# Group-norm statistics summed by four quadrant matmuls into four PSUM banks, in place of a masked spread and one matmul

A Trainium2 kernel in raw Bass, reviewed for correctness before it was run.

## The reference

~~~python
import numpy as np
import jax
import jax.numpy as jnp
def _softmax(x, axis=-1):
    return jax.nn.softmax(x, axis=axis)
def _gelu(x):
    return jax.nn.gelu(x, approximate=True)
def _silu(x):
    return jax.nn.silu(x)
def _sigmoid(x):
    return jax.nn.sigmoid(x)
def _layernorm(x, axis=-1, eps=1e-05):
    m = jnp.mean(x, axis=axis, keepdims=True)
    v = jnp.var(x, axis=axis, keepdims=True)
    return (x - m) / jnp.sqrt(v + eps)
def _scatter_add(tgt, idx, src, axis=0):
    return tgt.at[idx].add(src)
def _segment_sum(src, seg, n):
    return jax.ops.segment_sum(src, seg, n)
kernel_name = 'mk_conv_preact_d1_conv_nchw128_r4_0f927a'
def setup_inputs(seed: int=0):
    np.random.seed(seed)
    _w = jnp.asarray
    def _rec_inputs():
        import jax
        import jax.numpy as jnp
        _gk = jax.random.key(seed)
        x = -0.0003929 + 0.9999 * jax.random.normal(jax.random.fold_in(_gk, 1), (2, 32, 64, 64), jnp.float32)
        return x
    x = _rec_inputs()
    def _L0_conv_setup():
        import jax, jax.numpy as jnp
        import numpy as np
        from jax import lax
        BN_EPS = 0.001
        BN_S = float(1.0 / np.sqrt(1.0 + BN_EPS))
        DN = ('NCHW', 'OIHW', 'NCHW')
        def conv3(x, w, stride):
            return lax.conv_general_dilated(x, w, (stride, stride), [(1, 1), (1, 1)], dimension_numbers=DN)
        def conv1x1(x, w, stride):
            return lax.conv_general_dilated(x, w, (stride, stride), [(0, 0), (0, 0)], dimension_numbers=DN)
        def deconv2(x, w):
            n, c, h, wd = x.shape
            y = jnp.einsum('nchw,cokl->nohkwl', x, w)
            return y.reshape(n, w.shape[1], 2 * h, 2 * wd)
        def basic_block(x, w1, w2, stride=1, ds=None):
            out = jax.nn.relu(conv3(x, w1, stride) * BN_S)
            out = conv3(out, w2, 1) * BN_S
            identity = conv1x1(x, ds, stride) * BN_S if ds is not None else x
            return jax.nn.relu(out + identity)
        key = jax.random.key(seed)
        ks = jax.random.split(key, 18)
        D = 32
        w33 = lambda k: jax.random.normal(k, (D, D, 3, 3), jnp.float32) * 0.04
        w11 = lambda k: jax.random.normal(k, (D, D, 1, 1), jnp.float32) * 0.12
        wT = lambda k: jax.random.normal(k, (D, D, 2, 2), jnp.float32) * 0.06
        return {'x': jax.random.normal(ks[0], (2, D, 64, 64), jnp.float32), 'e0b0c1': w33(ks[1]), 'e0b0c2': w33(ks[2]), 'e0b1c1': w33(ks[3]), 'e0b1c2': w33(ks[4]), 'e1b0c1': w33(ks[5]), 'e1b0c2': w33(ks[6]), 'e1b0ds': w11(ks[7]), 'e1b1c1': w33(ks[8]), 'e1b1c2': w33(ks[9]), 'e2b0c1': w33(ks[10]), 'e2b0c2': w33(ks[11]), 'e2b0ds': w11(ks[12]), 'e2b1c1': w33(ks[13]), 'e2b1c2': w33(ks[14]), 'dec0w': wT(ks[15]), 'dec1w': wT(ks[16])}
    _L0_conv_all = _L0_conv_setup()
    _L0_conv_in = {k: v for k, v in _L0_conv_all.items() if k in ('e0b0c1', 'e0b0c2', 'e0b1c1', 'e0b1c2', 'e1b0c1', 'e1b0c2', 'e1b0ds', 'e1b1c1', 'e1b1c2', 'e2b0c1', 'e2b0c2', 'e2b0ds', 'e2b1c1', 'e2b1c2', 'dec0w', 'dec1w')}
    del _L0_conv_all
    return {'x': x, 'L0_conv_e0b0c1': _L0_conv_in['e0b0c1'], 'L0_conv_e0b0c2': _L0_conv_in['e0b0c2'], 'L0_conv_e0b1c1': _L0_conv_in['e0b1c1'], 'L0_conv_e0b1c2': _L0_conv_in['e0b1c2'], 'L0_conv_e1b0c1': _L0_conv_in['e1b0c1'], 'L0_conv_e1b0c2': _L0_conv_in['e1b0c2'], 'L0_conv_e1b0ds': _L0_conv_in['e1b0ds'], 'L0_conv_e1b1c1': _L0_conv_in['e1b1c1'], 'L0_conv_e1b1c2': _L0_conv_in['e1b1c2'], 'L0_conv_e2b0c1': _L0_conv_in['e2b0c1'], 'L0_conv_e2b0c2': _L0_conv_in['e2b0c2'], 'L0_conv_e2b0ds': _L0_conv_in['e2b0ds'], 'L0_conv_e2b1c1': _L0_conv_in['e2b1c1'], 'L0_conv_e2b1c2': _L0_conv_in['e2b1c2'], 'L0_conv_dec0w': _L0_conv_in['dec0w'], 'L0_conv_dec1w': _L0_conv_in['dec1w']}
def reference(x, L0_conv_e0b0c1, L0_conv_e0b0c2, L0_conv_e0b1c1, L0_conv_e0b1c2, L0_conv_e1b0c1, L0_conv_e1b0c2, L0_conv_e1b0ds, L0_conv_e1b1c1, L0_conv_e1b1c2, L0_conv_e2b0c1, L0_conv_e2b0c2, L0_conv_e2b0ds, L0_conv_e2b1c1, L0_conv_e2b1c2, L0_conv_dec0w, L0_conv_dec1w):
    import jax
    import jax.numpy as jnp
    def _L0_conv_ref(x, e0b0c1, e0b0c2, e0b1c1, e0b1c2, e1b0c1, e1b0c2, e1b0ds, e1b1c1, e1b1c2, e2b0c1, e2b0c2, e2b0ds, e2b1c1, e2b1c2, dec0w, dec1w):
        import jax, jax.numpy as jnp
        import numpy as np
        from jax import lax
        BN_EPS = 0.001
        BN_S = float(1.0 / np.sqrt(1.0 + BN_EPS))
        DN = ('NCHW', 'OIHW', 'NCHW')
        def conv3(x, w, stride):
            return lax.conv_general_dilated(x, w, (stride, stride), [(1, 1), (1, 1)], dimension_numbers=DN)
        def conv1x1(x, w, stride):
            return lax.conv_general_dilated(x, w, (stride, stride), [(0, 0), (0, 0)], dimension_numbers=DN)
        def deconv2(x, w):
            n, c, h, wd = x.shape
            y = jnp.einsum('nchw,cokl->nohkwl', x, w)
            return y.reshape(n, w.shape[1], 2 * h, 2 * wd)
        def basic_block(x, w1, w2, stride=1, ds=None):
            out = jax.nn.relu(conv3(x, w1, stride) * BN_S)
            out = conv3(out, w2, 1) * BN_S
            identity = conv1x1(x, ds, stride) * BN_S if ds is not None else x
            return jax.nn.relu(out + identity)
        x = basic_block(x, e0b0c1, e0b0c2)
        x = basic_block(x, e0b1c1, e0b1c2)
        f0 = x
        x = basic_block(x, e1b0c1, e1b0c2, stride=2, ds=e1b0ds)
        x = basic_block(x, e1b1c1, e1b1c2)
        f1 = x
        x = basic_block(x, e2b0c1, e2b0c2, stride=2, ds=e2b0ds)
        x = basic_block(x, e2b1c1, e2b1c2)
        x = (jax.nn.relu(deconv2(x, dec0w) * BN_S) + f1) * BN_S
        x = (jax.nn.relu(deconv2(x, dec1w) * BN_S) + f0) * BN_S
        return x
    def _gn(v, G=32, eps=1e-05):
        B_, C_, H_, W_ = v.shape
        g = v.reshape(B_, G, C_ // G, H_, W_)
        m = jnp.mean(g, axis=(2, 3, 4), keepdims=True)
        s = jnp.var(g, axis=(2, 3, 4), keepdims=True)
        return ((g - m) / jnp.sqrt(s + eps)).reshape(v.shape)
    def _ln_c(v, eps=1e-06):
        m = jnp.mean(v, axis=1, keepdims=True)
        s = jnp.var(v, axis=1, keepdims=True)
        return (v - m) / jnp.sqrt(s + eps)
    def _ln_t(v, eps=1e-05):
        m = jnp.mean(v, axis=-1, keepdims=True)
        s = jnp.var(v, axis=-1, keepdims=True)
        return (v - m) / jnp.sqrt(s + eps)
    def _to_tokens(v):
        B_, C_, H_, W_ = v.shape
        return v.reshape(B_, C_, H_ * W_).transpose(0, 2, 1)
    def _from_tokens(t, like):
        B_, C_, H_, W_ = like.shape
        return t.transpose(0, 2, 1).reshape(B_, C_, H_, W_)
    x = x + _L0_conv_ref(_gn(x), L0_conv_e0b0c1, L0_conv_e0b0c2, L0_conv_e0b1c1, L0_conv_e0b1c2, L0_conv_e1b0c1, L0_conv_e1b0c2, L0_conv_e1b0ds, L0_conv_e1b1c1, L0_conv_e1b1c2, L0_conv_e2b0c1, L0_conv_e2b0c2, L0_conv_e2b0ds, L0_conv_e2b1c1, L0_conv_e2b1c2, L0_conv_dec0w, L0_conv_dec1w)
    return x
_drawn_inputs = setup_inputs
def setup_inputs(seed=0):
    import zlib
    import numpy as np
    out = dict(_drawn_inputs(seed))
    spreads = {}
    factors = {'L0_conv_e1b0c1': 3.184,
     'L0_conv_e1b0c2': 2.812,
     'L0_conv_e1b1c1': 4.951,
     'L0_conv_e1b1c2': 4.057,
     'L0_conv_e2b0c1': 8.0,
     'L0_conv_e2b0c2': 8.0,
     'L0_conv_e2b0ds': 8.0,
     'L0_conv_e2b1c1': 8.0,
     'L0_conv_e2b1c2': 8.0,
     'L0_conv_dec0w': 7.486}
    for name, (base, spread) in spreads.items():
        noise = np.random.default_rng([zlib.crc32(name.encode()), seed]).standard_normal(out[name].shape)
        drawn = base * np.exp(spread * noise) if base else spread * noise
        out[name] = jnp.asarray(drawn.astype(out[name].dtype))
    for name, factor in factors.items():
        out[name] = (out[name] * factor).astype(out[name].dtype)
    return out
~~~

## The kernel before

This version passed the check below.

Parts that the change does not touch are left out, as marked.

~~~python
from contextlib import ExitStack
from concourse import mybir
F32 = mybir.dt.float32
F32R = mybir.dt.float32r
BF16 = mybir.dt.bfloat16
ACT = mybir.ActivationFunctionType
ALU = mybir.AluOpType
IMAGES, CH, SIDE = 2, 32, 64
P = 4 * CH
BLOCKS = [SIDE // 2, SIDE // 4, SIDE // 8]
ODD_ROWS = [b + 1 for b in BLOCKS]
ODD_COLS = [b + 1 for b in BLOCKS]
FLAT_PITCH = BLOCKS[0] + 1
FLAT = (BLOCKS[0] + 2) * FLAT_PITCH + 2
ODD0_PITCH = BLOCKS[0] + 1
PITCH = [b + 1 for b in BLOCKS]
MAP = [(b + 2) * (b + 1) + 2 for b in BLOCKS]
RUN = [(b + 1) * (b + 1) + 1 for b in BLOCKS]
EVEN_RUN = [b * (b + 1) for b in BLOCKS]
EARLY_RUN = 8 * PITCH[1]
BN_SCALE = float(1.0 / (1.0 + 0.001) ** 0.5)
GN_EPS = 1e-5
BANK = 512
BANKS = 8
STATS = 6
STATS_ROWS = [(0, 10), (10, 12), (22, 10)]
VALUES = STATS * len(STATS_ROWS)
NORM_ROWS = [(0, 12), (12, 20)]
LOW_ROWS = [(12, 11), (23, 9)]
WARM_UP = [22, 14]
FILL = 2
EARLY = 3
DEC0_BANKS = [4, 5, 6, 7]
BY_ACT = {3, 7}
STORES = [(0, 1), (1, 1), (3, 2), (5, 3)]
STORED_BY_ACT = 2
RAW_SLOTS = 4
RELU_SLOTS = 4
WEIGHTS = [
    ("e0b0c1", 4, 1.0), ("e0b0c2", 4, BN_SCALE ** 2), ("e0b1c1", 4, BN_SCALE), ("e0b1c2", 4, BN_SCALE),
    ("e1b0c1", 7, BN_SCALE), ("e1b0c2", 4, BN_SCALE), ("e1b0ds", 1, BN_SCALE),
    ("e1b1c1", 4, BN_SCALE), ("e1b1c2", 4, BN_SCALE),
    ("e2b0c1", 7, BN_SCALE), ("e2b0c2", 4, BN_SCALE), ("e2b0ds", 1, BN_SCALE),
    ("e2b1c1", 4, BN_SCALE), ("e2b1c2", 4, BN_SCALE),
    ("dec0w", 4, BN_SCALE), ("dec1w", 4, BN_SCALE ** 3),
]
STAGE_NAMES = [w[0] for w in WEIGHTS if not w[0].endswith("ds")]
STAGE = {name: s for s, name in enumerate(STAGE_NAMES)}
W_INDEX = {name: k for k, (name, _, _) in enumerate(WEIGHTS)}
def in_parts(k):
    return not WEIGHTS[k][0].startswith("e2") and WEIGHTS[k][0] != "dec0w"
WHOLE = [(1, 1), (1, 2), (2, 1), (2, 2), (0, 0)]
SIDES = [(0, 0, 2 * CH, 2 * CH, (0, 1)), (0, 2 * CH, 2 * CH, 2 * CH, (0, 2)),
         (1, 0, CH, CH, (1, 0)), (1, CH, 3 * CH, CH, (1, 0)),
         (1, 2 * CH, CH, CH, (2, 0)), (1, 3 * CH, 3 * CH, CH, (2, 0))]
SIDES_BY_ACT = {(1, 0): 2, (1, 1): 2, (2, 0): 3, (2, 1): 2}
class Stage:
    def __init__(self, name, kind, level, rows, residual=None, shortcut=None):
        self.name, self.kind, self.level, self.rows = name, kind, level, rows
        self.residual, self.shortcut = residual, shortcut
        self.together = level == 2 or kind in ("dec0", "dec1")
        self.direct = level > 0
        self.from_bank = self.direct and kind == "even"
        self.whole = name == "e1b1c2" or level == 2
        if kind in ("dec0", "dec1"):
            self.total = 2 if kind == "dec0" else 8
            return
        self.total = ODD_ROWS[level] if kind in ("odd", "down") else BLOCKS[level]
STAGES = [
# ... lines 70 to 84 left out
RELU_WIDTH = STAGES[0].rows * ODD_COLS[0] + 1
# ... lines 86 to 95 left out
PIECES = cut_pieces()
# ... lines 97 to 109 left out
def build(nc, x, consts, weights, out):
    ctx = ExitStack()
    with ctx:
        def sb(name, shape, dt=F32):
            return ctx.enter_context(nc.sbuf_tensor(name, shape, dt))
        def sem(name):
            return ctx.enter_context(nc.semaphore(name))
        x_sb = sb("x_sb", [P, IMAGES, 32, 32])
        normed = sb("normed", [P, IMAGES, 32, 32])
        block0 = sb("block0", [P, IMAGES, 32, 32])
        skip0 = sb("skip0", [P, 8, IMAGES, 2, 8, 8])
        skip1 = sb("skip1", [P, 2, 2, 2, IMAGES, 8, 8], F32R)
        result = sb("result", [P, 8, IMAGES * 2 * 64])
        split0 = sb("split0", [P, 2, IMAGES, 2, 2, MAP[1]], F32R)
        planes2 = sb("planes2", [P, IMAGES, 2, 2, MAP[2]])
        odd0 = sb("odd0", [P, 2, IMAGES, ODD_ROWS[0], ODD0_PITCH], F32R)
        flat1 = odd0[:].rearrange("p h i r c -> p (h i r c)")[:, 0:2 * IMAGES * MAP[1]].rearrange(
            "p (h i n) -> p h i n", h=2, i=IMAGES)
        flat2 = sb("flat2", [P, IMAGES, MAP[2]])
        odd2 = sb("odd2", [P, IMAGES, RUN[2]])
        corner2 = sb("corner2", [P, IMAGES, EVEN_RUN[2]])
        sides2 = sb("sides2", [P, 2, IMAGES, RUN[2]])
        last2 = sb("last2", [P, IMAGES, EVEN_RUN[2]])
        odd1_size, corner1_size = 2 * IMAGES * RUN[1], 2 * IMAGES * EVEN_RUN[1]
        shared = sb("shared", [P, 3 * odd1_size + corner1_size], F32R)
        flat0 = shared[:, 0:2 * IMAGES * FLAT].rearrange("p (h i n) -> p h i n", h=2, i=IMAGES)
        sides_1 = shared[:, 0:4 * IMAGES * RUN[1]].rearrange("p (s h i n) -> p s h i n", s=2, h=2, i=IMAGES)
        odd1 = shared[:, 2 * odd1_size:3 * odd1_size].rearrange("p (h i n) -> p h i n", h=2, i=IMAGES)
        corner1 = shared[:, 3 * odd1_size:3 * odd1_size + corner1_size].rearrange(
            "p (h i n) -> p h i n", h=2, i=IMAGES)
        odd = [odd0[:, :, :, :, 0:ODD_COLS[0]], odd1]
        up = shared[:, 3 * odd1_size:3 * odd1_size + 4 * 256].rearrange("p (h q n) -> p h q n", h=2, q=2)
        inside = [sb("inside0", [P, 1, ODD_ROWS[0] * PITCH[0]])] + \
            [sb(f"inside{v}", [P, v, RUN[v]]) for v in (1, 2)]
        zeros = sb("zeros", [P, BANK // 2], BF16)
        relu = sb("relu", [P, RELU_SLOTS, RELU_WIDTH])
        raw = sb("raw", [P, RAW_SLOTS, max(m for _, m, _ in WEIGHTS), P])
        w_sb = [sb(f"w_{n}", [P, 2, m, P], F32R) if in_parts(k) else sb(f"w_{n}", [P, 1, m, P])
                for k, (n, m, _) in enumerate(WEIGHTS)]
        same_channel = sb("same_channel", [P, P])
        quad_mask = sb("quad_mask", [P, 4])[:]
        eye_r = sb("eye_r", [P, P], F32R)
        stats = sb("stats", [P, IMAGES, VALUES])
        moments = sb("moments", [P, IMAGES, 2])
        eps4 = sb("eps4", [P, 2])
        scratch = sb("scratch", [P, IMAGES, 8])
        psum = ctx.enter_context(nc.psum_tensor("psum", [P, BANKS, BANK], F32))
        const_loaded = sem("const_loaded")
        eye_loaded = sem("eye_loaded")
        x_loaded = [[sem(f"x_loaded{i}_{h}") for h in range(len(STATS_ROWS))] for i in range(IMAGES)]
        w_loaded = [sem(f"w_loaded_{n}") for n, _, _ in WEIGHTS]
        zeros_set = sem("zeros_set")
        eye_ready = sem("eye_ready")
        ground_set = sem("ground_set")
        norm_step = sem("norm_step")
        stats_spread = sem("stats_spread")
        stats_summed = sem("stats_summed")
        moments_ready = sem("moments_ready")
        deviation = sem("deviation")
        scale_ready = sem("scale_ready")
        norm_ready = sem("norm_ready")
        norm_hi_first = sem("norm_hi_first")
        norm_hi = sem("norm_hi")
        norm_lo_first = sem("norm_lo_first")
        norm_lo = sem("norm_lo")
        w_hi = sem("w_hi")
        w_lo_first = sem("w_lo_first")
        w_lo = sem("w_lo")
        summed = sem("summed")
        relu_ready = sem("relu_ready")
        hi_ready = sem("hi_ready")
        lo_ready = sem("lo_ready")
        lo_kept = sem("lo_kept")
        hi_direct = sem("hi_direct")
        lo_direct = sem("lo_direct")
        map_ready = sem("map_ready")
        dec0_summed = sem("dec0_summed")
        up_hi = sem("up_hi")
        up_lo = sem("up_lo")
        last_summed = sem("last_summed")
        corner_by_dve = sem("corner_by_dve")
        sides_by_act = sem("sides_by_act")
        sides_by_dve = sem("sides_by_dve")
        corner_ready = sem("corner_ready")
        skip1_hi = sem("skip1_hi")
        skip1_ready = sem("skip1_ready")
        skip0_scaled = sem("skip0_scaled")
        skip0_added = sem("skip0_added")
        skip0_ready = sem("skip0_ready")
        result_relu = sem("result_relu")
        result_added = sem("result_added")
        result_ready = sem("result_ready")
        stored = sem("stored")
        def wait_w_lo(engine, k):
# ... lines 204 to 255 left out
        def bank_of(piece):
            return psum[:, piece.index % BANKS, :]
        def run_of(piece):
            stage = STAGES[piece.stage]
# ... lines 260 to 282 left out
                return flat_inside(half, piece.images, piece.row, piece.rows)
            return odd[1][:, half, piece.images[0]]
        def dec0_sums(row):
            return psum[:, DEC0_BANKS[2 * row]:DEC0_BANKS[2 * row] + 2, 0:128]
        def up_half(half, row):
            return up[:, half, row].rearrange("p (j n) -> p j n", j=2)
        def last_bank(n):
            return psum[:, n, 0:256]
        def skip0_of(n):
            return skip0[:, n].rearrange("p i j a b -> p (i j a b)")
        def side_copy(level, image, copy, run=None):
            side, to, start, count, (sy, sx) = copy
            run = (0, RUN[level]) if run is None else run
            first = sy // 2 * PITCH[level] + sx // 2
            if level == 2:
                return sides2[to:to + count, side, image], planes2[start:start + count, image, sy % 2, sx % 2,
                                                                   first:first + RUN[2]]
            source = split0[start:start + count, :, image, sy % 2, sx % 2, first + run[0]:first + run[1]]
            return sides_1[to:to + count, side, :, image, run[0]:run[1]], source.bitcast(F32)
        def corner_copy(level, image, q):
            first = PITCH[level] + 1
            if level == 2:
                return corner2[CH * q:CH * q + CH, image], planes2[0:CH, image, q // 2, q % 2,
                                                                   first:first + EVEN_RUN[2]]
            source = split0[0:CH, :, image, q // 2, q % 2, first:first + EVEN_RUN[1]]
            return corner1[CH * q:CH * q + CH, :, image], source.bitcast(F32)
        def skip1_source(i, j):
            first = PITCH[2] + 1
            lines = planes2[:, :, i, j, first:first + EVEN_RUN[2]]
            return lines.rearrange("p i (r c) -> p i r c", c=PITCH[2])[:, :, :, 0:BLOCKS[2]]
        def source_of_level(level, image):
            return last_piece(STAGE["e0b1c2" if level == 1 else "e1b1c2"], [image], BLOCKS[level - 1] - 1)
        LEVEL0 = [p for p in PIECES if STAGES[p.stage].level == 0 and STAGES[p.stage].kind != "dec1"]
        LAST = [p for p in PIECES if STAGES[p.stage].kind == "dec1"]
        LEVEL2 = {STAGES[p.stage].name: p for p in PIECES if STAGES[p.stage].level == 2}
        DEC0 = [p for p in PIECES if STAGES[p.stage].kind == "dec0"]
        spare = result[:].rearrange("p n c -> p (n c)")
        eye = spare[:, 4 * P:5 * P]
        spread = spare[:, 5 * P:5 * P + IMAGES * 4 * VALUES].rearrange("p (i q s) -> p i q s", i=IMAGES, q=4)
        block = ctx.enter_context(nc.Block())
        @block.sync
        def _(sp):
            def load_x(image):
                for n, (row, rows) in enumerate(STATS_ROWS):
                    sp.dma_start(x_sb[:, image, row:row + rows, :],
                                 x[:, image, row:row + rows, :]).then_inc(x_loaded[image][n], 16)
            load_x(0)
            sp.dma_start(same_channel[:], consts[:, 0:P]).then_inc(const_loaded, 16)
            for k, (name, products, _) in enumerate(WEIGHTS):
                if k >= RAW_SLOTS:
                    wait_raw_free(sp, k - RAW_SLOTS)
                sp.dma_start(raw[:, k % RAW_SLOTS, 0:products, :], weights[k][:]).then_inc(w_loaded[k], 16)
                if k == 0:
                    load_x(1)
                if k == 1:
                    sp.dma_start(eye, consts[:, P + 4:]).then_inc(eye_loaded, 16)
            for first, count in STORES:
                done = range(first + count)
                sp.wait_ge(result_ready, len([n for n in done if n not in BY_ACT]))
                if any(n in BY_ACT for n in done):
                    sp.wait_ge(result_added, len([n for n in done if n in BY_ACT]))
                sp.dma_start(out[:, first:first + count], result[:, first:first + count]).then_inc(stored, 16)
            sp.wait_ge(stored, 16 * (len(STORES) + 1))
        @block.gpsimd
        def _(pool):
            first = FLAT_PITCH + 1
            every = flat0.bitcast(F32).rearrange("p h i n -> p (h i) n")
            pool.memset(every[:, :, 0:first], 0.0)
            pool.memset(every[:, :, BLOCKS[0] * FLAT_PITCH + first - 1:], 0.0)
            pool.memset(every[:, :, first - 1 + FLAT_PITCH:BLOCKS[0] * FLAT_PITCH + 1:FLAT_PITCH],
                        0.0).then_inc(zeros_set, 1)
            def ground(lines, level):
                pitch, end = PITCH[level], (BLOCKS[level] + 1) * PITCH[level]
                pool.memset(lines[:, :, 0:pitch + 1], 0.0)
                pool.memset(lines[:, :, end:], 0.0)
                pool.memset(lines[:, :, 2 * pitch:end:pitch], 0.0).then_inc(zeros_set, 1)
            ground(split0[:].bitcast(F32).rearrange("p h i a b n -> p (h i a b) n"), 1)
            ground(planes2[:].rearrange("p i a b n -> p (i a b) n"), 2)
            ground(flat2[:], 2)
            for image in range(IMAGES):
                pool.wait_ge(norm_ready, 2 * image + 2)
                pool.wait_ge(norm_hi, image + 1)
                for row, rows in LOW_ROWS:
                    pool.tensor_tensor(flat_inside(1, [image], row, rows), normed[:, image, row:row + rows, :],
                                       flat_inside(0, [image], row, rows).bitcast(F32),
                                       ALU.subtract).then_inc(norm_lo, 1)
            for piece in LEVEL0:
                if STAGES[piece.stage].residual is None:
                    wait_half(pool, piece.index, 0)
                    pool.tensor_tensor(split_of(piece, 1), fp32_of(piece), split_of(piece, 0).bitcast(F32),
                                       ALU.subtract).then_inc(lo_ready, 1)
            pool.wait_ge(summed, last_piece(STAGE["e0b1c2"], range(IMAGES), BLOCKS[0] - 1) + 1)
# ... lines 375 to 390 left out
        def _(act):
            def weights_hi(k):
                _, products, scale = WEIGHTS[k]
                act.wait_ge(w_loaded[k], 16)
                act.activation(w_sb[k][:, 0], raw[:, k % RAW_SLOTS, 0:products, :], ACT.Copy,
                               scale=scale).then_inc(w_hi, 1)
# ... lines 397 to 409 left out
            for image in range(IMAGES):
                act.wait_ge(moments_ready, image + 1)
                act.activation(scratch[:, image, 0:1], moments[:, image, 1:2], ACT.Sqrt,
                               bias=eps4[:, 0:1], scale=4.0).then_inc(deviation, 1)
                if image == 0:
# ... lines 415 to 456 left out
                        source = normed[:, image, row::4, q % 2::2].rearrange("p a (b j) -> p a j b", j=2)
                        target = skip0[:, 4 * i + q, image].rearrange("p j a b -> p a j b")
                        last = act.activation(target, source, ACT.Copy)
                last.then_inc(skip0_ready, 1)
            gather_sides(2, 0)
            gather_corners(2, 0, range(2))
            gather_sides(2, 1)
            gather_corners(2, 0, range(2, 4))
            gather_corners(2, 1, range(3, 4))
            for i in range(2):
                for j in range(2):
                    last = act.activation(skip1[:, 0, i, j], skip1_source(i, j), ACT.Copy)
                last.then_inc(skip1_hi, 1)
            for row in range(2):
                act.wait_ge(dec0_summed, row + 1)
                act.activation(up_half(0, row), dec0_sums(row), ACT.Relu).then_inc(up_hi, 1)
            for n in sorted(BY_ACT):
                act.wait_ge(last_summed, n // 4 + 1)
                act.activation(result[:, n], last_bank(n), ACT.Relu).then_inc(result_relu, 1)
            act.wait_ge(result_ready, STORED_BY_ACT + 1)
            act.dma_start(out[:, STORED_BY_ACT], result[:, STORED_BY_ACT]).then_inc(stored, 16)
        @block.vector
        def _(dve):
            steps = [0]
            def step(instruction):
                steps[0] += 1
                instruction.then_inc(norm_step, 1)
                dve.wait_ge(norm_step, steps[0])
            def weights_lo(k):
                _, products, scale = WEIGHTS[k]
                dve.wait_ge(w_hi, k + 1)
                dve.scalar_tensor_tensor(out=w_sb[k][:, 1], in0=raw[:, k % RAW_SLOTS, 0:products, :], scalar=scale,
                                         in1=w_sb[k][:, 0].bitcast(F32), op0=ALU.mult,
                                         op1=ALU.subtract).then_inc(w_lo, 1)
            def add_stats(image):
                for n, (row, rows) in enumerate(STATS_ROWS):
                    dve.wait_ge(x_loaded[image][n], 16)
                    last = dve.bn_stats(stats[:, image, STATS * n:STATS * (n + 1)], x_sb[:, image, row:row + rows, :])
                step(last)
                dve.tensor_tensor(spread[:, image], stats[:, image].unsqueeze(1).to_broadcast([P, 4, VALUES]),
                                  quad_mask.unsqueeze(2).to_broadcast([P, 4, VALUES]),
                                  ALU.mult).then_inc(stats_spread, 1)
            def norm_rows(image, part):
                row, rows = NORM_ROWS[part]
                dve.tensor_scalar(normed[:, image, row:row + rows, :], x_sb[:, image, row:row + rows, :],
                                  moments[:, image, 0:1], scratch[:, image, 5:6], ALU.subtract,
                                  ALU.mult).then_inc(norm_ready, 1)
            def norm(image):
                dve.wait_ge(stats_summed, image + 1)
                dve.bn_aggr(moments[:, image], psum[:, BANKS - 1, 0:4 * VALUES]).then_inc(moments_ready, 1)
                mean, s = moments[:, image, 0:1], scratch[:, image]
                dve.wait_ge(moments_ready, image + 1)
                step(dve.tensor_scalar(s[:, 1:2], moments[:, image, 1:2], 4.0, 4.0 * GN_EPS, ALU.mult, ALU.add))
                dve.reciprocal(s[:, 3:4], s[:, 1:2]).then_inc(norm_step, 1)
                steps[0] += 1
                dve.wait_ge(deviation, image + 1)
                step(dve.reciprocal(s[:, 2:3], s[:, 0:1]))
                step(dve.scalar_tensor_tensor(out=s[:, 5:6], in0=s[:, 3:4], scalar=s[:, 0:1], in1=s[:, 2:3],
                                              op0=ALU.mult, op1=ALU.add))
                if image == 0:
                    dve.wait_ge(zeros_set, 1)
                row, rows = NORM_ROWS[0]
                dve.tensor_scalar(flat_inside(0, [image], row, rows), x_sb[:, image, row:row + rows, :], mean,
                                  s[:, 5:6], ALU.subtract, ALU.mult).then_inc(norm_hi_first, 1)
                dve.tensor_scalar(s[:, 6:7], s[:, 5:6], mean, -1.0, ALU.mult, ALU.mult).then_inc(scale_ready, 1)
                if image == 0:
                    dve.wait_ge(w_hi, 1)
                    dve.tensor_tensor(w_sb[0][:, 1], raw[:, 0, 0:4, :], w_sb[0][:, 0].bitcast(F32),
                                      ALU.subtract).then_inc(w_lo_first, 1)
            def norm_lo_rows(image):
                row, rows = NORM_ROWS[0]
                norm_rows(image, 0)
                dve.wait_ge(norm_ready, image * len(NORM_ROWS) + 1)
                dve.wait_ge(norm_hi_first, image + 1)
                dve.tensor_tensor(flat_inside(1, [image], row, rows), normed[:, image, row:row + rows, :],
                                  flat_inside(0, [image], row, rows).bitcast(F32),
                                  ALU.subtract).then_inc(norm_lo_first, 1)
                norm_rows(image, 1)
            dve.memset(zeros[:], 0.0)
            dve.memset(quad_mask, 0.0)
            dve.memset(eps4[:], 4.0 * GN_EPS).then_inc(ground_set, 1)
            def masks(levels):
                for v in levels:
                    last = dve.memset(inside[v][:], 1.0)
                step(last)
                for v in levels:
                    b = BLOCKS[v]
                    for m in range(IMAGES if v == 2 else 1):
                        mask = inside[v][:, m, 0:PITCH[v] ** 2].rearrange("p (r c) -> p r c", c=PITCH[v])
                        dve.memset(mask[0:64, 0, 0:b + 1], 0.0)
                        dve.memset(mask[64:128, b, 0:b + 1], 0.0)
                        if v > 0:
                            dve.memset(inside[v][:, m, RUN[v] - 1:], 0.0)
                        for i in range(2):
                            dve.memset(mask[64 * i:64 * i + 32, 1 - i:b + 1 - i, 0:1], 0.0)
                            last = dve.memset(mask[64 * i + 32:64 * i + 64, 1 - i:b + 1 - i, b:b + 1], 0.0)
                step(last)
            def side_copies(level, image, first, count):
                for copy in SIDES[first:first + count]:
                    last = dve.tensor_copy(*side_copy(level, image, copy))
                if first + count == len(SIDES):
                    last.then_inc(sides_by_dve, 1)
            def side_rests():
                first = SIDES_BY_ACT[1, 1]
                for copy in SIDES[first:-1]:
                    dve.tensor_copy(*side_copy(1, 1, copy))
                dve.tensor_copy(*side_copy(1, 1, SIDES[-1], (EARLY_RUN, RUN[1]))).then_inc(sides_by_dve, 1)
            masks([0])
            for q in range(4):
                last = dve.memset(quad_mask[CH * q:CH * q + CH, q:q + 1], 1.0)
            step(last)
            add_stats(0)
            norm(0)
            add_stats(1)
            norm_lo_rows(0)
            norm(1)
            norm_lo_rows(1)
            for piece in PIECES[:DEC0[0].index]:
                stage = STAGES[piece.stage]
                image, rows = piece.images[0], slice(piece.row, piece.row + piece.rows)
                dve.wait_ge(summed, piece.index + 1)
                sums = sums_of(piece)
                if stage.residual is None and not stage.from_bank and piece.index >= RELU_SLOTS:
                    before = PIECES[piece.index - RELU_SLOTS]
                    wait_half(dve, before.index, 1)
                if stage.level == 0:
                    sums = rows_0(sums, piece)
                    mask = rows_0(inside[0][:, 0, piece.row * PITCH[0]:(piece.row + piece.rows) * PITCH[0]], piece) \
                        if stage.kind == "odd" else None
                elif stage.kind != "even":
                    mask = inside[stage.level][:] if stage.level == 2 else inside[1][:, 0]
                if stage.name == "e1b1c2":
                    pairs = sums.rearrange("p (r a c) -> p a r c", a=2, c=PITCH[1])
                    for i in range(2):
                        last = dve.tensor_scalar(planes2_inside(image, i),
                                                 pairs[:, i, :, 0:BLOCKS[1]].rearrange("p r (c b) -> p b r c", b=2),
                                                 0.0, None, ALU.max)
                    last.then_inc(map_ready, 1)
                elif stage.name == "e2b0c2":
                    every = sums.rearrange("p i (r c) -> p i r c", c=PITCH[2])[:, :, :, 0:BLOCKS[2]]
                    dve.tensor_scalar(maps2_inside(), every, 0.0, None, ALU.max).then_inc(map_ready, 1)
                elif stage.name == "e2b1c2":
                    dve.tensor_scalar(last2[:], sums, 0.0, None, ALU.max).then_inc(map_ready, 1)
                elif stage.whole:
                    dve.scalar_tensor_tensor(out=odd2[:], in0=sums, scalar=0.0, in1=mask, op0=ALU.max,
                                             op1=ALU.mult).then_inc(map_ready, 1)
                elif stage.from_bank:
                    hi, lo = [map1_inside(half, image) for half in range(2)]
                    dve.tensor_scalar(hi, lines_of(sums, 1), 0.0, None, ALU.max).then_inc(hi_direct, 1)
# ... lines 606 to 608 left out
                for target, signal in [] if stage.from_bank or stage.whole else \
                        ([(split_of(piece, 0), hi_direct)] if stage.direct else []) + [(fp32_of(piece), relu_ready)]:
                    if stage.kind in ("odd", "down"):
                        last = dve.scalar_tensor_tensor(out=target, in0=sums, scalar=0.0, in1=mask,
                                                        op0=ALU.max, op1=ALU.mult)
                    elif stage.residual == "normed":
                        dve.wait_ge(norm_ready, 2 * image + 2)
# ... lines 616 to 652 left out
                    wait_half(dve, piece.index, 1)
                    first = SIDES_BY_ACT[stage.level + 1, image]
                    side_copies(stage.level + 1, image, first, len(SIDES) - first)
                    if stage.level == 1 and image == 1:
                        for q in range(3):
                            last = dve.tensor_copy(*corner_copy(2, 1, q))
                        last.then_inc(corner_by_dve, 1)
            for row in range(2):
                dve.wait_ge(up_hi, row + 1)
                dve.scalar_tensor_tensor(out=up_half(1, row), in0=dec0_sums(row), scalar=0.0,
                                         in1=up_half(0, row).bitcast(F32), op0=ALU.max,
                                         op1=ALU.subtract).then_inc(up_lo, 1)
            dve.wait_ge(skip0_ready, IMAGES)
            for n in range(8):
                if n in BY_ACT:
                    continue
                dve.wait_ge(last_summed, n // 4 + 1)
                dve.scalar_tensor_tensor(out=result[:, n], in0=last_bank(n), scalar=0.0, in1=skip0_of(n),
                                         op0=ALU.max, op1=ALU.add).then_inc(result_ready, 1)
        @block.tensor
        def _(pe):
            def products(target, terms, first=True, final=True, skip=False):
                for n, (w, moving) in enumerate(terms):
                    last = pe.matmul(target, w, moving, start=(first and n == 0),
                                     stop=(final and n == len(terms) - 1), skip_group_check=skip)
                return last
            def wait_source(piece, half):
                last = last_row_read(piece)
                if piece.stage == 0:
                    second = last >= NORM_ROWS[1][0]
                    pe.wait_ge(norm_lo_first if half else norm_hi_first, piece.images[0] + 1)
                    if second and half:
                        pe.wait_ge(norm_lo, 2 * piece.images[0] + (1 if last < sum(LOW_ROWS[0]) else 2))
                    elif second:
                        pe.wait_ge(norm_hi, piece.images[0] + 1)
                else:
                    wait_half(pe, last_piece(piece.stage - 1, piece.images, last), half)
            def sum_stats(image):
                pe.wait_ge(stats_spread, image + 1)
                pe.wait_ge(const_loaded, 16)
                pe.matmul(psum[:, BANKS - 1, 0:4 * VALUES], same_channel[:, 0:P],
                          spread[:, image].rearrange("p q s -> p (q s)"),
                          start=True, stop=True).then_inc(stats_summed, 1)
            def warm_up(count, bank=BANKS - 2):
                for _ in range(count):
                    pe.matmul(psum[:, bank, 0:256], zeros[:, 0:P], zeros[:, 0:256], start=True, stop=True)
            def dec1_round(row, part, moving, first=False, final=False):
                w = w_sb[W_INDEX["dec1w"]]
                for q in range(4):
                    lines = slice(CH * q, CH * q + CH)
                    last = pe.matmul(last_bank(4 * row + q), w[lines, part, q],
                                     moving[lines, row].rearrange("p (j i n) -> p i j n", j=2, i=IMAGES),
                                     start=first, stop=final, skip_group_check=True)
                return last
            skip_flat = skip1[:].rearrange("p h r j i a b -> p h r (j i a b)")
            skip_rounds = [(0, 0), (1, 0), (0, 1)]
            def skip_round(row, n):
                part, half = skip_rounds[n]
                dec1_round(row, part, skip_flat[:, half], first=(n == 0))
            pe.wait_ge(ground_set, 1)
            warm_up(WARM_UP[0])
            sum_stats(0)
            warm_up(WARM_UP[1])
            pe.wait_ge(zeros_set, 1)
            for piece in [p for p in PIECES[:DEC0[0].index] if STAGES[p.stage].level < 2]:
                stage = STAGES[piece.stage]
                k = W_INDEX[stage.name]
                w = w_sb[k]
                images, level = piece.images, stage.level
                if piece.index >= BANKS:
                    wait_relu(pe, piece.index - BANKS)
                if piece.stage == STAGE["e1b0c1"]:
                    pe.wait_ge(zeros_set, 4)
                if piece.stage == STAGE["e1b1c1"]:
                    pe.wait_ge(zeros_set, 5)
                target = sums_of(piece)
                flat_columns = piece.rows * FLAT_PITCH + piece.rows * FLAT_PITCH % 2
                if stage.kind == "odd" and level == 0:
                    target = bank_of(piece)[:, 0:flat_columns]
                elif level == 0:
                    target = rows_0(target, piece)
# ... lines 734 to 805 left out
            def sums_2(name):
                piece = LEVEL2[name]
                wait_relu(pe, piece.index - BANKS)
                return sums_of(piece)
            def shifted(maps, s, run):
# ... lines 811 to 824 left out
            for image in range(IMAGES):
                wait_half(pe, source_of_level(2, image), 0)
                for n in range(EARLY):
                    pe.matmul(target[:, image], w[:, 0, n], whole[n][:, image], start=(image == 0 and n == 0),
                              stop=False, skip_group_check=True)
            products(target, [(w[:, 0, n], whole[n]) for n in range(EARLY, len(WHOLE))], first=False, final=False,
                     skip=True)
            pe.wait_ge(sides_by_act, 2 * IMAGES)
            pe.wait_ge(sides_by_dve, 2 * IMAGES)
            products(target, [(w[:, 0, len(WHOLE) + side], sides2[:, side]) for side in range(2)], first=False,
                     skip=True).then_inc(summed, 1)
            target = sums_2("e2b0c2")
            pe.wait_ge(w_hi, W_INDEX["e2b0ds"] + 1)
            pe.wait_ge(corner_by_dve, 1)
            pe.wait_ge(corner_ready, 2 * IMAGES)
            products(target, [(w_sb[W_INDEX["e2b0ds"]][:, 0, 0], corner2[:])], final=False)
            wait_relu(pe, LEVEL2["e2b0c2"].index + 1 - BANKS)
            warm_up(1, (LEVEL2["e2b0c2"].index + 1) % BANKS)
            even_2("e2b0c2", target, first=False)
            target = sums_2("e2b1c1")
# ... lines 845 to 859 left out
            def dec0_quadrant(q):
                of_q = slice(CH * q, CH * q + CH)
                return pe.matmul(psum[:, DEC0_BANKS[q], 0:128], w[of_q, 0, q], lines[of_q], start=True, stop=True)
            pe.wait_ge(w_hi, W_INDEX["dec0w"] + 1)
            wait_half(pe, DEC0[0].index - 2, 1)
# ... lines 865 to 873 left out
            pe.wait_ge(up_lo, 1)
            dec1_round(0, 0, up[:, 1], final=True).then_inc(last_summed, 1)
            pe.wait_ge(up_lo, 2)
            pe.wait_ge(skip1_ready, 2)
# ... lines 878 to 881 left out
            dec1_round(1, 1, up[:, 0])
            dec1_round(1, 0, up[:, 1], final=True).then_inc(last_summed, 1)
def blocks_of(image_map):
    n, c, h, w = image_map.shape
# ... lines 886 to 916 left out
def kernel(**inputs):
# ... lines 918 to 922 left out
    consts = np.zeros((P, 2 * P + 4), np.float32)
    consts[:, 0:P] = part[:, None] % CH == part[None, :] % CH
    consts[:, P:P + 4] = part[:, None] // CH == np.arange(4)[None, :]
    consts[:, P + 4:] = part[:, None] == part[None, :]
    arrays["consts_in"] = consts
# ... lines 928 to 939 left out
    ap = {n: nc.dram_tensor(n, a.shape, F32, kind="ExternalInput").ap() for n, a in arrays.items()}
    out = nc.dram_tensor("out", (P, 8, IMAGES * 2 * 64), F32, kind="ExternalOutput").ap()
    build(nc, ap["x_in"], ap["consts_in"], [ap[n + "_in"] for n, _, _ in WEIGHTS], out)
    got = run_bass_kernel_spmd(nc, [arrays], core_ids=[0]).results[0]["out"]
    got = got.reshape(2, 2, CH, 2, 2, 2, IMAGES, 2, 8, 8)
    return np.ascontiguousarray(got.transpose(6, 2, 8, 3, 4, 0, 9, 7, 5, 1).reshape(IMAGES, CH, SIDE, SIDE))
~~~

## The change

The group-norm statistics of each channel lie in four partition quadrants and must reach every partition of that channel. Instead of spreading `stats` over four masked copies on the Vector engine and summing them with one 128-row matmul, the tensor engine now multiplies each 32-partition slice of `stats` by the matching rows of `same_channel`, one PSUM bank per quadrant. `bn_aggr` then reads the 18 values of all four banks in one instruction. This drops `quad_mask`, `spread` and a Vector step from the critical path. The warm-up before the first sum is shortened to match, and the load of the second image waits behind the first weight.

~~~diff
--- before.py
+++ after.py
@@ -26,9 +26,10 @@
 STATS_ROWS = [(0, 10), (10, 12), (22, 10)]
 VALUES = STATS * len(STATS_ROWS)
 NORM_ROWS = [(0, 12), (12, 20)]
 LOW_ROWS = [(12, 11), (23, 9)]
-WARM_UP = [22, 14]
+WARM_UP = [18, 14]
+STATS_BANKS = [4, 5, 6, 7]
 FILL = 2
 EARLY = 3
 DEC0_BANKS = [4, 5, 6, 7]
 BY_ACT = {3, 7}
@@ -146,9 +147,8 @@
         raw = sb("raw", [P, RAW_SLOTS, max(m for _, m, _ in WEIGHTS), P])
         w_sb = [sb(f"w_{n}", [P, 2, m, P], F32R) if in_parts(k) else sb(f"w_{n}", [P, 1, m, P])
                 for k, (n, m, _) in enumerate(WEIGHTS)]
         same_channel = sb("same_channel", [P, P])
-        quad_mask = sb("quad_mask", [P, 4])[:]
         eye_r = sb("eye_r", [P, P], F32R)
         stats = sb("stats", [P, IMAGES, VALUES])
         moments = sb("moments", [P, IMAGES, 2])
         eps4 = sb("eps4", [P, 2])
@@ -161,9 +161,9 @@
         zeros_set = sem("zeros_set")
         eye_ready = sem("eye_ready")
         ground_set = sem("ground_set")
         norm_step = sem("norm_step")
-        stats_spread = sem("stats_spread")
+        stats_ready = sem("stats_ready")
         stats_summed = sem("stats_summed")
         moments_ready = sem("moments_ready")
         deviation = sem("deviation")
         scale_ready = sem("scale_ready")
@@ -317,9 +317,8 @@
         LEVEL2 = {STAGES[p.stage].name: p for p in PIECES if STAGES[p.stage].level == 2}
         DEC0 = [p for p in PIECES if STAGES[p.stage].kind == "dec0"]
         spare = result[:].rearrange("p n c -> p (n c)")
         eye = spare[:, 4 * P:5 * P]
-        spread = spare[:, 5 * P:5 * P + IMAGES * 4 * VALUES].rearrange("p (i q s) -> p i q s", i=IMAGES, q=4)
         block = ctx.enter_context(nc.Block())
         @block.sync
         def _(sp):
             def load_x(image):
@@ -332,8 +331,9 @@
                 if k >= RAW_SLOTS:
                     wait_raw_free(sp, k - RAW_SLOTS)
                 sp.dma_start(raw[:, k % RAW_SLOTS, 0:products, :], weights[k][:]).then_inc(w_loaded[k], 16)
                 if k == 0:
+                    sp.wait_ge(w_loaded[0], 16)
                     load_x(1)
                 if k == 1:
                     sp.dma_start(eye, consts[:, P + 4:]).then_inc(eye_loaded, 16)
             for first, count in STORES:
@@ -491,20 +491,17 @@
             def add_stats(image):
                 for n, (row, rows) in enumerate(STATS_ROWS):
                     dve.wait_ge(x_loaded[image][n], 16)
                     last = dve.bn_stats(stats[:, image, STATS * n:STATS * (n + 1)], x_sb[:, image, row:row + rows, :])
-                step(last)
-                dve.tensor_tensor(spread[:, image], stats[:, image].unsqueeze(1).to_broadcast([P, 4, VALUES]),
-                                  quad_mask.unsqueeze(2).to_broadcast([P, 4, VALUES]),
-                                  ALU.mult).then_inc(stats_spread, 1)
+                last.then_inc(stats_ready, 1)
             def norm_rows(image, part):
                 row, rows = NORM_ROWS[part]
                 dve.tensor_scalar(normed[:, image, row:row + rows, :], x_sb[:, image, row:row + rows, :],
                                   moments[:, image, 0:1], scratch[:, image, 5:6], ALU.subtract,
                                   ALU.mult).then_inc(norm_ready, 1)
             def norm(image):
                 dve.wait_ge(stats_summed, image + 1)
-                dve.bn_aggr(moments[:, image], psum[:, BANKS - 1, 0:4 * VALUES]).then_inc(moments_ready, 1)
+                dve.bn_aggr(moments[:, image], psum[:, STATS_BANKS[0]:STATS_BANKS[3] + 1, 0:VALUES]).then_inc(moments_ready, 1)
                 mean, s = moments[:, image, 0:1], scratch[:, image]
                 dve.wait_ge(moments_ready, image + 1)
                 step(dve.tensor_scalar(s[:, 1:2], moments[:, image, 1:2], 4.0, 4.0 * GN_EPS, ALU.mult, ALU.add))
                 dve.reciprocal(s[:, 3:4], s[:, 1:2]).then_inc(norm_step, 1)
@@ -532,9 +529,8 @@
                                   flat_inside(0, [image], row, rows).bitcast(F32),
                                   ALU.subtract).then_inc(norm_lo_first, 1)
                 norm_rows(image, 1)
             dve.memset(zeros[:], 0.0)
-            dve.memset(quad_mask, 0.0)
             dve.memset(eps4[:], 4.0 * GN_EPS).then_inc(ground_set, 1)
             def masks(levels):
                 for v in levels:
                     last = dve.memset(inside[v][:], 1.0)
@@ -561,11 +557,8 @@
                 for copy in SIDES[first:-1]:
                     dve.tensor_copy(*side_copy(1, 1, copy))
                 dve.tensor_copy(*side_copy(1, 1, SIDES[-1], (EARLY_RUN, RUN[1]))).then_inc(sides_by_dve, 1)
             masks([0])
-            for q in range(4):
-                last = dve.memset(quad_mask[CH * q:CH * q + CH, q:q + 1], 1.0)
-            step(last)
             add_stats(0)
             norm(0)
             add_stats(1)
             norm_lo_rows(0)
@@ -687,13 +680,15 @@
                         pe.wait_ge(norm_hi, piece.images[0] + 1)
                 else:
                     wait_half(pe, last_piece(piece.stage - 1, piece.images, last), half)
             def sum_stats(image):
-                pe.wait_ge(stats_spread, image + 1)
+                pe.wait_ge(stats_ready, image + 1)
                 pe.wait_ge(const_loaded, 16)
-                pe.matmul(psum[:, BANKS - 1, 0:4 * VALUES], same_channel[:, 0:P],
-                          spread[:, image].rearrange("p q s -> p (q s)"),
-                          start=True, stop=True).then_inc(stats_summed, 1)
+                for q in range(4):
+                    of_q = slice(CH * q, CH * q + CH)
+                    last = pe.matmul(psum[:, STATS_BANKS[q], 0:VALUES], same_channel[of_q, 0:P], stats[of_q, image],
+                                     start=True, stop=True)
+                last.then_inc(stats_summed, 1)
             def warm_up(count, bank=BANKS - 2):
                 for _ in range(count):
                     pe.matmul(psum[:, bank, 0:256], zeros[:, 0:P], zeros[:, 0:256], start=True, stop=True)
             def dec1_round(row, part, moving, first=False, final=False):
~~~

## The check

The check is the build for the chip, then a run in the instruction-level simulator with its race detector on. The run must end, and the outputs must be finite and agree with the reference within bounds. The ways it can end:

A. it passes
B. a data race: two accesses to the same memory (SBUF, PSUM or DRAM) that nothing orders, a PSUM bank conflict among them
C. a semaphore race: a wait that different increments can meet, or an increment or clear that is not ordered with a wait and can change what the wait sees
D. deadlock or hang: instructions wait on each other for ever, whether the build finds the cycle, the simulator stops, or the run times out
E. NaN or inf turns up in an output or on the way
F. wrong values: finite, but they differ from the reference by more than the check allows
G. a read of memory that was never written or still holds another tile's data, or an access out of bounds
H. the build refuses the kernel: no space, an operand or instruction that the hardware rules do not allow, or a check of the builder such as low-precision accumulation
I. the chip stops the program with an error

## The review, before the run

**PSUM banks, the riskiest part.** The stats sums used to sit in bank 7 only, at `psum[:, BANKS - 1, 0:4 * VALUES]`. They now fill columns 0:18 of banks 4, 5, 6 and 7 through `STATS_BANKS[q]`. The other user of PSUM at this point is `def warm_up(count, bank=BANKS - 2)`, which the change leaves alone. Its default bank is 8 - 2 = 6, and it writes `psum[:, bank, 0:256]` with products of zeros. Bank 6, columns 0:18, is exactly where quadrant 2's statistics go.

The PE order is `warm_up(WARM_UP[0])`, `sum_stats(0)`, `warm_up(WARM_UP[1])`, `pe.wait_ge(zeros_set, 1)`.
- The 18 matmuls before `sum_stats(0)` are harmless. They precede it on the same engine, and `start=True` overwrites what they left.
- The 14 matmuls after it are not harmless. `last.then_inc(stats_summed, 1)` fires on the q = 3 matmul. DVE passes `dve.wait_ge(stats_summed, image + 1)` and starts `bn_aggr` over `psum[:, STATS_BANKS[0]:STATS_BANKS[3] + 1, 0:VALUES]`, which reads banks 4 to 7.
- Meanwhile PE goes straight into warm-up matmuls on bank 6. Nothing stands between them: there is no wait on `moments_ready`, and the next PE wait is on `zeros_set`, after the warm-ups and unrelated to the read.

So a DVE read and a PE write of the same bytes of bank 6 are unordered. The Trainium skill's PSUM page treats a TensorE write beside a VectorE read of one bank and quadrant as a collision, even without shared bytes. Here the bytes are shared too, and quadrant 2's counts, means and variances could be replaced by zeros before they are read. In the old version bank 6 and bank 7 were disjoint, so the same warm-up was safe.

**Reuse for image 1.** `sum_stats(1)` rewrites banks 4 to 7 after `stats_ready` reaches 2. That increment comes from `add_stats(1)`, which follows `norm(0)` and its `dve.wait_ge(moments_ready, image + 1)`. The first `bn_aggr` is therefore finished. The call site of `sum_stats(1)` and any fill around it are not shown; fill on the default bank would repeat the same hazard.

**Semaphores.** `stats_ready` gets one increment per image, on the third `bn_stats`, and PE waits for 1 and 2. `stats_summed` gets one per image, after four in-order matmuls. Removing `step(last)` removes the increment and its wait together, so `steps[0]` stays consistent.

**DMA order.** `sp.wait_ge(w_loaded[0], 16)` follows the DMA that satisfies it on the same queue, so it cannot block for ever.

**Arithmetic.** `same_channel[of_q, 0:P]` has one 1 per column, at k % 32 == m % 32, so bank 4+q holds quadrant q's statistics on every partition. The stream to `bn_aggr` is 4 × 18 values in the same order as the former 72.

**Operands.** Both matmul inputs start at partition 32q, as `dec0_quadrant` already does with fp32 data. The four row tiles write different banks. A read across several banks is already used by `dec0_sums`. A three-dimensional input to `bn_aggr` is a small build risk.

**Uninitialised reads.** All 18 columns of `stats` are written before `stats_ready`, and all four bank slices before `stats_summed`. `quad_mask` and `spread` have no remaining use in the code shown.

**Least trust:** `warm_up(WARM_UP[1])` on its default bank 6, directly behind `sum_stats(0)`.

Chances: A 3%, B 90%, C 1%, D 1%, E 1%, F 2%, G 0.5%, H 1%, I 0.5%.

Forecast: B

## The result

The version failed with a data race.

~~~text
PsumBankConflict: PSUM bank conflict (core 0): DVE READ(psum) and the earlier PE WRITE(psum) both use PSUM bank 6, partitions 0-31, and nothing orders them: the earlier instruction is PE instruction #36 and engine DVE is only synchronized with PE instructions through #22. Two engines may not access one 2048-byte PSUM bank within the same 32-partition quadrant at the same time, reads included and whether or not their bytes overlap (here partitions 0-127 on PE and 0-127 on DVE): the bank is one single-ported RAM per partition and the hardware does not arbitrate. On trn2 the NEFF runs to completion and NRT reports TRAINIUM_NC_ERROR_TYPE_PSUM_COLLISION (NRT_EXEC_COMPLETED_WITH_ERR, code 1004), a colliding read can return corrupted data and a colliding Activation or DVE write is mostly dropped; measured for every pairing of a PE write, an Activation read or write and a DVE read or write in one block, clean across quadrants and across banks. Order the two with a semaphore wait, or put them on different banks. (neuron-cc's scheduler fences such pairs, in a pass concourse does not run; Tile serializes the accesses to each PSUM bank.)
Prior Instruction I-640 :  PE Matmult out=[dt.float32@psum_set+3072:[[4096, 128], [1, 256]]] in=[dt.bfloat16@zeros_set:[[256, 128], [1, 256]], dt.bfloat16@zeros_set:[[256, 128], [1, 128]]] start_tensor_calc=True stop_tensor_calc=True tile_size=(128, 128) tile_position=(0, 0) 
Current Instruction I-342 : DVE BNStatsAggregate wait:S[stats_summed]>=1 out=[dt.float32@moments_set:[[4, 128], [1, 2]]] in=[dt.float32@psum_set+2048:[[4096, 128], [512, 4], [1, 18]]]  update:S[moments_ready]++1
Prior Instruction Traceback:
  File 
~~~

## The repair

A later version passed the same check. Against the failing version:

~~~diff
--- before.py
+++ after.py
@@ -682,19 +682,19 @@
                     wait_half(pe, last_piece(piece.stage - 1, piece.images, last), half)
             def sum_stats(image):
                 pe.wait_ge(stats_ready, image + 1)
                 pe.wait_ge(const_loaded, 16)
                 for q in range(4):
                     of_q = slice(CH * q, CH * q + CH)
                     last = pe.matmul(psum[:, STATS_BANKS[q], 0:VALUES], same_channel[of_q, 0:P], stats[of_q, image],
                                      start=True, stop=True)
                 last.then_inc(stats_summed, 1)
-            def warm_up(count, bank=BANKS - 2):
+            def warm_up(count, bank=STATS_BANKS[0] - 1):
                 for _ in range(count):
                     pe.matmul(psum[:, bank, 0:256], zeros[:, 0:P], zeros[:, 0:256], start=True, stop=True)
             def dec1_round(row, part, moving, first=False, final=False):
                 w = w_sb[W_INDEX["dec1w"]]
                 for q in range(4):
                     lines = slice(CH * q, CH * q + CH)
                     last = pe.matmul(last_bank(4 * row + q), w[lines, part, q],
                                      moving[lines, row].rearrange("p (j i n) -> p i j n", j=2, i=IMAGES),
                                      start=first, stop=final, skip_group_check=True)
~~~

## Why

**The fault.** The change gave the statistics four PSUM banks, `STATS_BANKS = [4, 5, 6, 7]`, and left the warm-up helper at its old default, `def warm_up(count, bank=BANKS - 2)`. `BANKS` is 8, so the warm-ups write bank 6, columns 0:256. `STATS_BANKS[2]` is also 6, and the sums of quadrant 2 lie there in columns 0:18.

The tensor engine's order is `warm_up(WARM_UP[0])`, `sum_stats(0)`, `warm_up(WARM_UP[1])`, `pe.wait_ge(zeros_set, 1)`. The last of the four statistics matmuls carries `last.then_inc(stats_summed, 1)`. That releases the Vector engine's `dve.wait_ge(stats_summed, image + 1)`, and `bn_aggr` reads columns 0:18 of banks 4 to 7. At the same time the tensor engine goes on to 14 more matmuls into bank 6. It waits for nothing from the Vector engine before them.

**The message by arithmetic.** Counting matmuls only, `warm_up(WARM_UP[0])` gives #1 to #18, `sum_stats(0)` gives #19 to #22, and `warm_up(WARM_UP[1])` gives #23 to #36. The tool says the Vector engine is synchronized through #22, which is the matmul that raises `stats_summed`. The conflicting write is #36, the last of the 14.

The addresses agree. A partition holds 8 × 512 = 4096 values, so `psum_set+3072` is bank 6. The read starts at 2048, bank 4, and takes four steps of 512 with 18 values each.

Before the change, `bn_aggr` read only bank 7, at `psum[:, BANKS - 1, 0:4 * VALUES]`. The same warm-ups in bank 6 were therefore harmless, and that version passed.

**The repair.** Its one changed line makes the default `bank=STATS_BANKS[0] - 1`, which is 3. The statistics read covers banks 4 to 7, so the warm-ups no longer share a bank with it. This cures the fault: neither bytes nor banks overlap any more, and no semaphore is needed for this pair. It also ties the default to `STATS_BANKS`, as the bank below the first entry; a list that began at 0 would make the index -1 and need a fresh look.

The rest of the failing change has no part in the message: the removal of `quad_mask` and `spread`, the renamed semaphore, and the added `sp.wait_ge(w_loaded[0], 16)`. Cutting the first warm-up from 22 to 18 moves only the instruction numbers. The four matmuls themselves and the strided `bn_aggr` input are unchanged in the version that passed.

A wait on `moments_ready` between `sum_stats(0)` and the second warm-up would order the two as well, but would hold the tensor engine idle during the read. This is not run.

**What is not settled.** The call of `sum_stats(1)` and any filler warm-ups among the first pieces lie in lines left out. Bank 3 also serves the pieces whose `piece.index % BANKS` is 3. That these uses are safe rests on the passing run, not on the lines printed. Whether the failing version would also have given wrong numbers is not known, because the run stopped at the conflict.

## On a chip

Yes, it could do harm: the Trainium skill's PSUM page says that a tensor engine write and a Vector engine read of one bank and quadrant at the same time raise a collision error at the end of the run and can corrupt the read. The code adds that the warm-ups write zero products over the very columns being read, so a late enough read could find quadrant 2's sums gone. No run on a chip is shown.

## The review in hindsight

The review was right, in cause and in letter. The deciding step was to evaluate the untouched default `bank=BANKS - 2` as 6 and lay it beside the new `STATS_BANKS`, then to separate the warm-ups before `sum_stats(0)` from those after it. It found no wait on `moments_ready` between the release of `bn_aggr` and the next 14 matmuls, and the tool's #22 and #36 match that account.

One check is thinner than it looks. The paragraph on image 1 closes the reuse of banks 4 to 7 only against the first `bn_aggr`. Those banks also serve pieces through `psum[:, piece.index % BANKS, :]`, and the Vector engine reads pieces only after `norm(1)`. `sum_stats(1)` therefore must not come after any piece in banks 4 to 7 has been summed, and a later piece must not write those banks before the second `bn_aggr` has read them. The lines that would settle this are left out, and the repaired version passed.

## What to carry to other kernels

When a result spreads from one PSUM bank to several, list every other writer and reader of the new banks, including helpers whose bank is a default argument the change does not touch. Matmuls that only keep the array busy are real PSUM writes: they need a bank and quadrant that no other engine is accessing at the time, and must not overwrite a result still to be read. Look especially at what the producing engine issues right after the increment that releases the reader: on the tensor engine an increment carried by a matmul orders that matmul and the earlier ones before the read, and holds back none of the later ones.
